# A change to a kernel

A Trainium2 kernel in raw Bass. Each change is traced through the code before it is run; then its result is given, and at the end why.

## The kernel

This version passes the check below. Parts that the changes do not touch are left out, as marked.

~~~python
import concourse.bass as bass
from concourse import mybir
from contextlib import ExitStack
F32, BF16, I32, U8 = mybir.dt.float32, mybir.dt.bfloat16, mybir.dt.int32, mybir.dt.uint8
ALU = mybir.AluOpType
ACT = mybir.ActivationFunctionType
AX = mybir.AxisListType
P = 128
NT = 16
BN = P * NT
GT = 8
ET = 8
HT = 4
D = 64
H = 128
DE = 32
EPS = 1e-5
# ... lines 18 to 23 stand in the diff
        self.nb = -(-nodes // BN) + 1
        self.nb += self.nb % 2
        self.tiles = self.nb * NT
        self.etiles = self.nb * ET
        assert self.etiles * P >= edges
        self.ix_columns = -(-self.etiles // IX) * IX
        self.rows = self.nb * BN
        assert nodes < self.rows - BN
        self.pad_node = (self.nb - 1) * BN
        self.wide = -(-(self.tiles + NT) // P) * P
def build(nc, z, a, out):
    ctx = ExitStack()
    NB = z.nb
    def sb(name, shape, dt=F32):
        return ctx.enter_context(nc.sbuf_tensor(name, shape, dt))
    def dram(name, shape, dt=F32):
        return nc.dram_tensor(name, shape, dt).ap()
    sets = [[ctx.enter_context(nc.semaphore(f"set{k}_{i}")) for i in range((78, 66)[k])] for k in range(2)]
    names, current = {}, [0]
    soft, base, first = {}, {}, [0]
# ... lines 44 to 46 left out
    def S(name):
        if name in POOL_DMAS:
            key = kept(name)
            if key not in soft:
                soft[key] = ctx.enter_context(nc.semaphore(key))
            return soft[key]
        if name not in names:
            names[name] = sets[current[0]][len(names)]
        return names[name]
# ... lines 56 to 63 left out
    def start_at_one(sp, semaphores):
        for s in semaphores:
            sp.sem_clear(s)
            sp.sem_inc(s, 1)
    def now(uses):
        return uses + (1 + first[0])
    def before(uses):
        return uses + first[0]
    def landed(name, uses, dmas=1):
        return uses * (16 * dmas) + (16 * dmas + since(name))
    s1_t, n1_t = dram("s1_t", [z.rows, H]), dram("n1_t", [z.rows, H])
    s2_t, n2_t = dram("s2_t", [z.rows, D]), dram("n2_t", [z.rows, D])
    x1_t, y1_t, y2_t = (dram(n, [z.rows, D]) for n in ("x1_t", "y1_t", "y2_t"))
# ... lines 77 to 97 stand in the diff
    w0 = sb("w0", [P, H])
    w1 = sb("w1", [P, 2 * H])
    w2 = sb("w2", [P, H])
    wg1, wg2, wi1, wi2 = (sb(n, [P, P]) for n in ("wg1", "wg2", "wi1", "wi2"))
    wm1 = sb("wm1", [P, H])
    wm1e = sb("wm1e", [P, H])
    wm2 = sb("wm2", [P, P])
    wu1, wu2 = sb("wu1", [P, H]), sb("wu2", [P, P])
    b0c, bg1c, bi1c, bm1c, bu1c = (sb(n, [P, 1]) for n in ("b0c", "bg1c", "bi1c", "bm1c", "bu1c"))
    b1r, b2r, bg2r, bi2r, bm2r, bu2r = (
        sb(n, [P, w]) for n, w in (("b1r", H), ("b2r", D), ("bg2r", D), ("bi2r", D), ("bm2r", D), ("bu2r", D)))
    ps_all = ctx.enter_context(nc.psum_tensor("ps_all", [P, 8 * 512], F32))
# ... lines 110 to 117 stand in the diff
    load_b = [work(f"load_b{u}", NT * D * 4) for u in range(2)]
    store_a = [work(f"store_a{u}", NT * H * 4) for u in range(2)]
    store_b = [work(f"store_b{u}", NT * H * 4) for u in range(2)]
# ... lines 121 to 124 left out
    bytes8 = [sb(f"bytes8_{u}", [P, HOT], U8) for u in range(2)]
# ... lines 126 to 128 left out
    def setup():
        pro = ExitStack()
        def tb(name, shape, dt=F32):
            return pro.enter_context(nc.sbuf_tensor(name, shape, dt))
# ... lines 133 to 135 left out
        def part(n, dt=I32):
            v = ring_i[:, used[0]:used[0] + n]
            used[0] += n
            assert used[0] <= RING_H
            return v if dt == I32 else v.bitcast(dt)
        src_i, dst_i, nxt_i = part(E), part(E), part(E)
        t_i, u_i, v_i = part(E), part(E), part(E)
        hi_f, lo_f, gt_f = part(E, F32), part(E, F32), part(E, F32)
# ... lines 144 to 161 stand in the diff
        NW = z.wide // P
        with nc.Block() as block:
            n_loads = [0]
            @block.sync
            def _(sp):
# ... lines 167 to 192 left out
                    load(b[0:D, :], col(n))
                    load(b[D:P, :], col(n))
                for b, n in ((b1r, "L0_gnn_b1"), (b2r, "L0_gnn_b2"), (bg2r, "L1_gnn_b2"), (bi2r, "L2_gnn_b2"),
# ... lines 196 to 220 stand in the diff
                pool.memset(tri[:, :], 1.0).then_inc(S("poolc"), 1)
                pool.wait_ge(S("poolc"), 1)
                pool.affine_select(out=tri[:, :], in_=tri[:, :], compare_op=ALU.is_gt, fill=0.0, base=0,
# ... lines 224 to 226 left out
                pool.affine_select(out=ident[:, :], in_=ident[:, :], compare_op=ALU.not_equal, fill=1.0, base=0,
                                   pattern=[[-1, P]], channel_multiplier=1).then_inc(S("poolc"), 1)
                pool.iota(iota_i[:, :], pattern=[[1, P]], base=0, channel_multiplier=0).then_inc(S("iotas"), 1)
# ... lines 230 to 236 stand in the diff
                        pool.wait_ge(S("winf"), c - 1)
                    for k, ix in enumerate((kw, kw2)):
                        pool.indirect_dma_start(
                            out=win_g[:, c % 2, k, :], out_offset=None, in_=a["dst_rows"],
                            in_offset=bass.IndirectOffsetOnAxis(ap=ix[:, c:c + 1], axis=0)).then_inc(S(f"wing{c % 2}"), 16)
            @block.vector
            def _(ve):
                k = [0]
                def step(ins):
                    k[0] += 1
                    ins.then_inc(S("chain"), 1)
                    ve.wait_ge(S("chain"), k[0])
                V = nc.vector
                for w in (wg1, wg2, wi1, wi2, wm1e, wm2, wu2):
                    last = V.memset(w[:, :], 0.0)
                last.then_inc(S("zeroed"), 1)
# ... lines 253 to 281 left out
                for s in range(steps):
                    if s >= 2:
                        ve.wait_ge(S("hist"), s - 1)
                    for d, v in enumerate((hi_f, lo_f)):
                        V.tensor_tensor(oh[:, s % 2, d, :, :],
                                        i32_f.unsqueeze(1).to_broadcast([P, CH, 32]),
                                        v[:, s * CH:(s + 1) * CH].unsqueeze(2).to_broadcast([P, CH, 32]),
                                        ALU.is_equal).then_inc(S("ohs"), 1)
                ve.wait_ge(S("hist"), steps)
                C, INC, EXC, ENDS, A, B, CC, DD = range(8)
                step(V.tensor_copy(sc[:, C, :], ps[0][0:32, 0:32]))
                step(V.tensor_tensor_scan(sc[:, INC, :], ones[0:32, :], sc[:, C, :], 0.0, ALU.mult, ALU.add))
                V.tensor_copy(sc[:, 10, 0:1], sc[:, INC, 31:32]).then_inc(S("tot"), 1)
                ve.wait_ge(S("rowp"), 1)
                step(V.tensor_copy(sc[:, 10, 1:2], ps[1][0:32, 0:1]))
                step(V.tensor_scalar(sc[:, ENDS, :], sc[:, INC, :], sc[:, 10, 1:2], None, ALU.add))
                step(V.tensor_tensor(sc[:, EXC, :], sc[:, ENDS, :], sc[:, C, :], ALU.subtract))
# ... lines 299 to 306 stand in the diff
                step(V.tensor_scalar(sc[:, CC, :], sc[:, DD, :], float(2 * ET - 2), None, ALU.is_gt))
                step(V.tensor_tensor(sc[:, B, :], sc[:, B, :], sc[:, CC, :], ALU.add))
                step(V.tensor_scalar(sc[:, CC, :], sc[:, DD, :], float(-ET), None, ALU.is_lt))
                step(V.tensor_tensor(sc[:, B, :], sc[:, B, :], sc[:, CC, :], ALU.add))
                step(V.tensor_scalar(sc[:, CC, :], sc[:, 11, :], float(z.tiles - NT), None, ALU.is_lt))
                step(V.tensor_tensor(sc[:, B, :], sc[:, B, :], sc[:, CC, :], ALU.mult))
                step(V.tensor_reduce(viol[0:32, 1:2], sc[:, B, :], AX.X, ALU.add))
                V.tensor_tensor(viol[:, 2:3], viol[:, 0:1], viol[:, 1:2], ALU.add).then_inc(S("viol"), 1)
# ... lines 315 to 336 stand in the diff
                for s in range(steps):
                    pe.wait_ge(S("ohs"), 2 * s + 2)
                    for k in range(CH):
                        last = pe.matmul(ps[0][0:32, 0:32], oh[:, s % 2, 0, k, :], oh[:, s % 2, 1, k, :],
                                         start=(s + k == 0), stop=(s == steps - 1 and k == CH - 1))
                    last.then_inc(S("hist"), 1)
                pe.wait_ge(S("tot"), 1)
                pe.wait_ge(S("poolc"), 4)
                pe.matmul(ps[1][0:32, 0:1], tri[:, :], sc[:, 10, 0:1], start=True, stop=True).then_inc(S("rowp"), 1)
                pe.wait_ge(S("viol"), 1)
                pe.matmul(ps[2][0:1, 0:1], viol[:, 2:3], ones[:, 0:1], start=True, stop=True).then_inc(S("violp"), 1)
                for c in range(NW):
# ... lines 349 to 355 stand in the diff
    g_rows, g_old = work("g_rows", H * 4), work("g_old", H * 4)
    g_new, g_same, g_low = work("g_new", H * 4), work("g_same", P * 4), work("g_low", P * 4)
    g_mask = sb("g_mask", [P, P])
    g_dst = sb("g_dst", [P, P], I32)
# ... lines 360 to 362 left out
    class General:
        def __init__(self, sums, width, table=None, direct=None):
            self.sums, self.width, self.table, self.direct = sums, width, table, direct
        def sync(self, sp):
            W = self.width
            sp.wait_ge(S("g_zero"), now(0))
            with sp.Fori(0, z.nb) as m:
                sp.dma_start(block_of(self.sums, m, W), store_a[0][:, 0:NT * W]).then_inc(S("g_cleared"), 16)
            def tile(m, t):
                k = m * ET + t
                sp.wait_ge(S("g_same"), before(k))
                sp.dma_start(g_dst[:, :], a["dst_rows"][bass.ds(k, 1), :].rearrange("o e -> (o e)").partition_broadcast(P)).then_inc(S("g_dst"), 16)
# ... lines 375 to 381 left out
        def gpsimd(self, pool):
            W = self.width
# ... lines 384 to 406 left out
        def vector(self, ve):
            W = self.width
# ... lines 409 to 415 left out
                def step(ins):
                    c[0] += 1
                    ins.then_inc(S("g_chain"), 1)
                    ve.wait_ge(S("g_chain"), before(k * 6 + c[0]))
# ... lines 420 to 434 left out
        def tensor(self, pe):
            W = self.width
# ... lines 437 to 458 left out
    def bodies(eng, body, by=2, behind=2):
# ... lines 460 to 465 left out
    def exists(m):
        return not isinstance(m, int) or m < NB
# ... lines 468 to 478 left out
    def gather_pool(pool, table, W, pitch, parts):
        def block(m, v, i, c):
            if v % 4 == 0:
                pool.wait_ge(S("ix"), landed("ix", c))
            if not isinstance(m, int) or m >= 2:
                pool.wait_ge(S(f"rows{v % 2}"), landed(f"rows{v % 2}", i - 1, ET))
            n = ET // len(parts)
            for k, summed in enumerate(parts):
# ... lines 487 to 489 left out
                for t in range(k * n, k * n + n):
                    at = v * ET + t
                    pool.indirect_dma_start(
                        out=slot_rows(at, W, pitch), out_offset=None, in_=table,
                        in_offset=bass.IndirectOffsetOnAxis(ap=ix_now[:, at:at + 1], axis=0)).then_inc(S(f"rows{v % 2}"), 16)
        for m in range(min(RB, NB)):
            block(m, m, m // 2, m // 4)
        n = max(NB - RB, 0) // RB
        if n:
            with pool.Fori(1, n + 1) as it:
                for v in range(RB):
# ... lines 501 to 532 stand in the diff
    def tiles3(ap, W=D):
        return ap.rearrange("p (j w) -> p j w", w=W)
    def per_node(table, m, q):
        return table[:, bass.ds(m * NT + q * GT, GT)].unsqueeze(2).to_broadcast([P, GT, D])
    def row(b, W=D, n=GT):
# ... lines 538 to 540 left out
    def norm_center(ve, m, pre, act_groups=()):
        V = nc.vector
        for q in range(2):
            ve.wait_ge(S(f"pre{q}"), now(m))
            V.tensor_reduce(stat[:, q, 0, :], tiles3(pre(q)), AX.X, ALU.add).then_inc(S(f"rs{q}"), 1)
        for q in range(2):
# ... lines 547 to 549 left out
            V.tensor_scalar(stat[:, q, 1, :], stat[:, q, 0, :], -1.0 / D, None, ALU.mult).then_inc(S(f"nm{q}"), 1)
# ... lines 551 to 555 left out
    def norm_square(act, m, q, pre, by_act=False, adds=False):
        A = nc.scalar
        if by_act:
            act.wait_ge(S(f"nm{q}"), now(m))
            for j in range(GT):
                last = A.activation(store_a[1][:, (NT + q * GT + j) * D:(NT + q * GT + j + 1) * D], pre(q)[:, j * D:(j + 1) * D], ACT.Square,
                                    bias=stat[:, q, 1, j:j + 1], accum_out=stat[:, q, 2, j:j + 1])
            last.then_inc(S(f"vs{q}"), 1)
        elif adds:
            act.wait_ge(S(f"xc{q}"), now(m))
            act.wait_ge(S(f"sd{q}"), before(m))
            for j in range(GT):
                last = A.activation(sq[q][:, j * D:(j + 1) * D], tmp[0][q][:, j * D:(j + 1) * D], ACT.Square,
# ... lines 569 to 578 left out
    def norm_apply(act, m, q, pre, to):
        act.wait_ge(S(f"shift{q}"), now(m))
        for j in range(GT):
            last = nc.scalar.activation(group(to, q)[:, j * D:(j + 1) * D], pre(q)[:, j * D:(j + 1) * D], ACT.Identity,
                                        bias=stat[:, q, 5, j:j + 1], scale=stat[:, q, 4, j:j + 1])
        last.then_inc(S(f"out{q}"), 1)
    def norm_var(ve, m, act_groups=()):
# ... lines 586 to 589 left out
    def norm_out(ve, m, to, act_groups=()):
        V = nc.vector
# ... lines 592 to 603 left out
    class Pass:
        ahead = 3
        double = True
        W = D
        pitch = D
# ... lines 609 to 625 left out
        def next_index(self, sp, m, i, v):
            if v % 4 == 2 and exists(m + 6):
                c = m // 4 if isinstance(m, int) else self.chunk
                for k in range(2):
                    name = f"{self.rows_signal}{k}"
                    sp.wait_ge(S(name), landed(name, i, self.rows_dmas))
                sp.wait_ge(S("ix"), landed("ix", c + 1, self.lists))
# ... lines 633 to 635 left out
        def sync_loop(self, sp, windows):
# ... lines 637 to 647 left out
            def next_inputs(m, u):
                if exists(m + 2):
                    for name in self.consumed:
                        sp.wait_ge(S(name), now(m))
                    self.load_block(sp, m + 2, u)
                    if not windows:
# ... lines 654 to 663 stand in the diff
                    self.sync_hot_first(sp, m, i, u)
                for table, buf, W, signals in self.stores:
                    for name in signals:
                        sp.wait_ge(S(name), now(m))
                    sp.dma_start(block_of(table, m, W), buf[u][:, 0:NT * W]).then_inc(S(f"put{u}"), 16)
# ... lines 669 to 687 left out
        def inputs_in(self, eng, i, u):
            eng.wait_ge(S(f"in{u}"), landed(f"in{u}", i, len(self.loads)))
        def stored(self, eng, i, u):
            eng.wait_ge(S(f"put{u}"), before(i * 16 * len(self.stores)))
        def sums_here(self, ve, m, i, u, q, windows):
            if windows:
                ve.wait_ge(S(f"agg{q}"), now(m))
# ... lines 695 to 702 stand in the diff
            return ps[q]
        def bank_free(self, pe, m, q):
            pe.wait_ge(S(f"mean{q}"), before(m))
        def collect(self, pe, m, i, u, q, places):
# ... lines 707 to 710 left out
            pe.wait_ge(S(f"hot{q}"), now(m))
            self.bank_free(pe, m, q)
            sums(pe, range(q * GT, q * GT + GT), lambda j, n: self.bank(u, q)[:, (j % GT) * D:(j % GT + n) * D],
                 D, self.hot_at(u), places).then_inc(S(f"agg{q}"), 1)
        def hot_at(self, u):
            return RING_D + u * HOT if self.double else RING_H
        hot_used = ("agg0", "agg1")
        from_kept = False
        tensor_behind = 2
        def hot(self, ve, m, u, q, windows):
            if windows and exists(m) and not self.from_kept:
# ... lines 722 to 728 stand in the diff
        def load_kept(self, sp, m, u):
            sp.dma_start(bytes8[u][:, :], kept_block(m)).then_inc(S(f"kept{u}"), 16)
        def load_kept_first(self, sp):
            for m in range(4):
                if m >= 2:
                    for q in range(2):
                        sp.wait_ge(S(f"hot{q}"), now(m - 2))
                self.load_kept(sp, m, m % 2)
        def load_kept_next(self, sp, m, u):
            if exists(m + 4):
                for q in range(2):
                    sp.wait_ge(S(f"hot{q}"), now(m + 2))
                self.load_kept(sp, m + 4, u)
        def widen_group(self, act, m, i, u, q, windows):
            if not windows or not exists(m):
                return
            act.wait_ge(S(f"kept{u}"), landed(f"kept{u}", i))
            if not isinstance(m, int) or m >= 2:
                act.wait_ge(S(self.hot_used[q]), before(m - 1))
            nc.scalar.activation(hot_matrices(self.hot_at(u), q), kept_matrices(u, q), ACT.Copy).then_inc(S(f"hot{q}"), 1)
# ... lines 749 to 811 left out
    def pair_transposes(pe, src, bank):
        for r in range(GT // 2):
            last = pe.transpose(bank[:, r * P:(r + 1) * P], src[:, r * P:(r + 1) * P], ident[:, :])
        return last
    def pair_products(pe, lhs, w, bank):
        for r in range(GT // 2):
            last = pe.matmul(bank[:, r * P:(r + 1) * P], lhs[:, r * P:(r + 1) * P], w[:, :], start=True, stop=True)
        return last
    class Sage2(Pass):
# ... lines 821 to 824 left out
            return ps[q + 6 * u]
        def bank_free(self, pe, m, q):
            if not isinstance(m, int) or m >= 2:
# ... lines 828 to 833 stand in the diff
        def load_kept_after(self, sp, back, m, u):
            for q in range(2):
                sp.wait_ge(S(f"hot{q}"), now(m - back))
# ... lines 837 to 842 left out
        def gather_in(self, ve, m, i, u, windows):
# ... lines 844 to 847 left out
            for q in range(2):
                agg = self.sums_here(ve, m, i, u, q, windows)
                ve.wait_ge(S(f"xc{q}"), before(m))
                V.tensor_tensor(tiles3(tmp[1][q][:, :]), tiles3(agg), per_node(invdeg, m, q), ALU.mult).then_inc(S(f"mean{q}"), 1)
# ... lines 852 to 966 left out
        def front(self, pe, m, i, u, windows, places=None):
# ... lines 968 to 984 left out
            self.front(pe, *later(m, i, u), windows, places)
    class Gcn2(Pass):
# ... lines 987 to 992 stand in the diff
            if not isinstance(m, int) or m >= 2:
                pe.wait_ge(S(f"mean{q}"), before(m - 1))
        def pre(self, u):
            return lambda q: (tmp[1], sq)[u][q][:, :]
        def take_block(self, ve, m, i, u, windows):
# ... lines 998 to 1005 left out
            for q in range(2):
                ve.wait_ge(S(f"mean{q}"), now(m))
                ve.wait_ge(S(f"out{q}"), before(m - 1) if exists_before(m) else before(0))
                V.tensor_tensor(tiles3(self.pre(u)(q)), tiles3(tmp[0][q][:, :]), per_node(dis, m, q), ALU.mult).then_inc(S(f"scaled{q}"), 1)
# ... lines 1010 to 1040 left out
                self.collect(pe, *later(m, i, u), 1, self.places(m + 1, 1))
            self.front(pe, *later(m, i, u), windows)
    class Gin(Pass):
# ... lines 1044 to 1049 stand in the diff
            self.inputs_in(ve, i, u)
            agg = self.sums_here(ve, m, i, u, q, windows)
            ve.wait_ge(S(f"tr{q}"), before(m))
            nc.vector.tensor_tensor(load_a[q][:, 0:GT * D], agg, group(load_b[u], q), ALU.add).then_inc(S(f"mean{q}"), 1)
        def vector(self, ve, m, i, u, windows):
# ... lines 1055 to 1057 left out
            for q in range(2):
                ve.wait_ge(S(f"mm{q}"), now(m))
                ve.wait_ge(S(f"out{q}"), before(m))
                V.tensor_tensor(tiles3(tmp[0][q][:, :]), tiles3(ps[6 + q]), row(bi2r), ALU.add).then_inc(S(f"sum{q}"), 1)
            for q in range(2):
                ve.wait_ge(S(f"last{q}"), now(m))
                V.scalar_tensor_tensor(tmp[1][q][:, :], group(load_b[u], q), 2.0, tmp[1][q][:, :], ALU.mult, ALU.add).then_inc(S(f"pre{q}"), 1)
# ... lines 1065 to 1123 left out
    CT = 4
    def tile_transposes(pe, src, bank):
        for r in range(CT):
            last = pe.transpose(bank[:, r * P:(r + 1) * P], src[:, r * P:(r + 1) * P], ident[:, :])
        return last
    def tile_products(pe, lhs, w, bank):
        for r in range(CT):
            last = pe.matmul(bank[:, r * P:(r + 1) * P], lhs[:, r * P:(r + 1) * P], w, start=True, stop=True)
        return last
    class Chunks(Pass):
# ... lines 1134 to 1140 stand in the diff
            if c == 0:
                self.rows_in(pe, i, u)
            if c % 2 == 0:
                pe.wait_ge(S(f"hot{c // 2}"), now(m))
            pe.wait_ge(S(f"mean{c}"), before(m))
            W = self.pitch
            sums(pe, range(c * CT, c * CT + CT), lambda j, n: ps[c][:, (j % CT) * W:(j % CT + n) * W],
                 W, self.hot_at(u), places).then_inc(S(f"agg{c}"), 1)
# ... lines 1149 to 1151 left out
        def tensor_loop(self, pe, windows):
# ... lines 1153 to 1156 left out
            bodies(pe, lambda m, i, u: self.tensor(pe, m, i, u, windows), by=TURN if windows else 2, behind=self.tensor_behind)
    class Sage0(Chunks):
        pitch = D + 1
        ahead = 2
# ... lines 1161 to 1166 stand in the diff
            if not exists(m):
                return
            V = nc.vector
            for c in (2 * q, 2 * q + 1):
                cols = lambda t: t[:, bass.ds(m * NT + c * CT, CT)]
                if windows:
                    ve.wait_ge(S(f"agg{c}"), now(m))
                    agg = tiles3(ps[c][:, 0:CT * (D + 1)], D + 1)
                    V.tensor_scalar(cols(deg).unsqueeze(2), agg[:, :, D:D + 1], 0.0, None, ALU.add).then_inc(S(f"deg{q}"), 1)
                    ve.wait_ge(S(f"deg{q}"), before(m * 2 + (c % 2 + 1)))
                    agg = agg[:, :, 0:D]
                else:
                    ve.wait_ge(S(f"sums{u}"), landed(f"sums{u}", i))
                    agg = tiles3(general_sums(u, D)[:, c * CT * D:(c + 1) * CT * D])
                V.tensor_scalar(stat[:, q, 0, 0:CT], cols(deg), 1.0, None, ALU.max).then_inc(S(f"least{q}"), 1)
                ve.wait_ge(S(f"least{q}"), before(m * 2 + (c % 2 + 1)))
                V.reciprocal(cols(invdeg), stat[:, q, 0, 0:CT]).then_inc(S(f"inv{q}"), 1)
                ve.wait_ge(S(f"inv{q}"), before(m * 2 + (c % 2 + 1)))
                ve.wait_ge(S(f"tr{c}"), before(m))
                V.tensor_tensor(tiles3(load_b[q][:, (c % 2) * CT * P:(c % 2 + 1) * CT * P], P)[:, :, D:P], agg,
                                cols(invdeg).unsqueeze(2).to_broadcast([P, CT, D]), ALU.mult).then_inc(S(f"mean{c}"), 1)
        def vector_loop(self, ve, windows):
# ... lines 1189 to 1195 stand in the diff
            V = nc.vector
            def own(c):
                ve.wait_ge(S(f"nmm{c}"), now(m))
                V.tensor_tensor(tiles3(store_a[u][:, c * 512:(c + 1) * 512], H), tiles3(ps[7], H), row(b1r, H, CT), ALU.add).then_inc(S(f"s1{c}"), 1)
# ... lines 1200 to 1208 left out
        def hot(self, ve, m, u, q, windows):
# ... lines 1210 to 1212 left out
        def narrow(self, act, m, i, u, q):
            act.wait_ge(S(f"hot{q}"), now(m))
            act.wait_ge(S(f"stow{u}"), before(i * 16))
            nc.scalar.activation(kept_matrices(u, q), hot_matrices(self.hot_at(u), q), ACT.Copy).then_inc(S(f"narrow{q}"), 1)
# ... lines 1217 to 1225 left out
        def scalar(self, act, m, i, u, windows):
            A = nc.scalar
# ... lines 1228 to 1294 left out
    class Sage1(Chunks):
        W = H
# ... lines 1297 to 1302 stand in the diff
        def take(self, ve, m, i, u, q, windows):
            if not exists(m):
                return
            self.inputs_in(ve, i, u)
            for c in (2 * q, 2 * q + 1):
# ... lines 1308 to 1310 left out
                else:
                    ve.wait_ge(S(f"sums{u}"), landed(f"sums{u}", i))
                    agg = general_sums(u, H)[:, c * 512:(c + 1) * 512]
                ve.wait_ge(S(f"tr{c}"), before(m))
                for r in range(CT):
                    last = nc.vector.scalar_tensor_tensor(
# ... lines 1317 to 1319 left out
                last.then_inc(S(f"mean{c}"), 1)
# ... lines 1321 to 1329 left out
        def scalar(self, act, m, i, u, windows):
            A = nc.scalar
# ... lines 1332 to 1363 left out
    class Messages(Pass):
        def emit(self):
            other = next_pass(self.number)
            gathered = store_a
            with nc.Block() as block:
# ... lines 1369 to 1402 left out
                def _(pool):
                    def general():
                        def body(m, v, c):
                            if v % 4 == 0:
                                pool.wait_ge(S("ix"), landed("ix", c, 2))
                            for h in range(2):
                                pool.wait_ge(S(f"tr{h}"), before(m))
                                gate(pool)
                                for t in range(HT):
                                    for k, ix in enumerate((ix_now, ix_dst)):
                                        to, at = t * P + k * D, v * ET + h * HT + t
# ... lines 1414 to 1468 left out
    class Update(Pass):
# ... lines 1470 to 1474 left out
        def pairs(self, u, h):
# ... lines 1476 to 1509 left out
        def gpsimd_windows(self, pool):
            def block(m, v, i, c):
# ... lines 1512 to 1519 left out
                for h in range(2):
                    for t in range(HT):
                        for k, ix in enumerate((ix_now, ix_dst)):
                            to, at = t * P + k * D, v * ET + h * HT + t
# ... lines 1524 to 1624 left out
        def turn(self, pe, kind, c, m, i, u, windows):
            n, s = self.use(kind, c, m), c % 2
            if kind == "m":
                pe.wait_ge(S(f"pair{u}"), landed(f"pair{u}", i + 1, 2 * ET))
                source = self.pairs(u, c)
            else:
                pe.wait_ge(S(f"mean{c // 2}"), now(m))
                pe.wait_ge(S(f"own{c // 2}"), now(m))
                source = load_a[c // 2][:, s * 512:(s + 1) * 512]
            self.wait_former(pe, "ev", kind, c, m, windows)
            tile_transposes(pe, source, ps[2 + s]).then_inc(S(f"{kind}tr{s}"), 1)
        def hidden(self, pe, kind, c, m, i, u, windows):
# ... lines 1637 to 1639 left out
            if kind == "m":
                pe.wait_ge(S(f"edges{u}"), landed(f"edges{u}", i + 1))
# ... lines 1642 to 1644 left out
                pe.matmul(ps[4 + s], wu1[:, :], tp[s][:, :], start=True, stop=True).then_inc(S(f"uhid{s}"), 1)
        def products(self, pe, kind, c, m, windows):
            n, s = self.use(kind, c, m), c % 2
# ... lines 1648 to 1661 stand in the diff
                 D, self.hot_at(u), places).then_inc(S(f"agg{q}"), 1)
        def tensor_loop(self, pe, windows):
            if windows:
# ... lines 1665 to 1674 left out
        def tensor(self, pe, m, i, u, windows):
            both = windows and exists(m + 2)
# ... lines 1677 to 1725 left out
                V.tensor_scalar(dis[:, :], above, 2.0, None, ALU.mult).then_inc(S("dis"), 1)
# ... lines 1727 to 1753 left out
                            nc.vector.tensor_scalar(deg[:, bass.ds(m * NT, NT)], tiles3(general_sums(0, D))[:, :, 0], 0.0, None, ALU.add).then_inc(S("deg"), 1)
# ... lines 1755 to 1764 left out
        Sage1(4, n1_t, General(sums2_t, H, table=n1_t)).emit()
        Sage2(5, n2_t, General(sums_t, D, table=n2_t)).emit()
        Gcn1(6, y1_t, General(sums_t, D, table=y1_t)).emit()
        Gcn2(7, y2_t, General(sums_t, D, table=y2_t)).emit()
        Gin(8, x2_t, General(sums_t, D, table=x2_t)).emit()
        Messages(9, x3_t, None).emit()
        Update(10, None, General(sums_t, D, direct=msg_t)).emit()
# ... lines 1772 to 1807 left out
~~~

## The check

Each version is built for the chip and then run in the instruction-level simulator with its race detector on. The run must end, and the outputs must be finite and agree with the reference within bounds. A version can fail by a data race, a semaphore race, a deadlock, NaN or inf, wrong values, a read of memory that it has not written, or a refusal by the build. The simulator fills memory that was never written with NaN and refuses most reads of bytes that still belong to an earlier tile. The race detector takes semaphore waits and drains, with what follows from them, as order. Queue order serves between TensorE's matmuls and transposes, except in the row-tile case below; on another engine it does not order a compute instruction's write after an earlier compute instruction's read, whatever the distance. It also counts as data races, when nothing orders them, two engines on one PSUM bank and 32-partition quadrant, reads included; two matmuls from different row tiles of one tiling mode into one bank and quadrant; and two Pool instructions in which different Q7 cores both read or both write the same 16 partitions, the cores being counted from each operand's start partition. A wait on an engine's compute instruction covers its earlier compute instructions. Most reads of SBUF or PSUM bytes last written under another tensor's name are refused, padding included.

## Change 1, to the kernel above

~~~diff
--- before.py
+++ after.py
@@ -18,6 +18,8 @@
 RB = 8
 RING = RB * ET
 IX = 4 * ET
+SKEWS = 4
+STEP = P // SKEWS
 class Sizes:
     def __init__(self, nodes, edges):
         self.nodes, self.edges = nodes, edges
@@ -77,21 +79,22 @@
     x2_t, x3_t = dram("x2_t", [z.rows, D]), dram("x3_t", [z.rows, D])
     msg_t = dram("msg_t", [z.etiles * P, D])
     sums_t, sums2_t = dram("sums_t", [z.rows, D]), dram("sums2_t", [z.rows, H])
-    hot_d = dram("hot_d", [z.nb * P, 2 * GT * NT * P // GT], U8)
+    hot_d = dram("hot_d", [z.nb * P, NT * P], U8)
     win_d = dram("win_d", [z.wide], I32)
-    slot_d = dram("slot_d", [2, z.wide], I32)
-    pref_d = dram("pref_d", [3, 32 * 32], I32)
+    slot_d = dram("slot_d", [3, z.wide], I32)
+    skew_d = dram("skew_d", [z.wide], I32)
+    pref_d = dram("pref_d", [5, 32 * 32], I32)
     def block_of(table, m, width):
         return table[bass.ds(m * BN, BN), :].rearrange("(p j) f -> p (j f)", p=P)
     src_ix = sb("src_ix", [P, z.ix_columns], I32)
     dst_ix = sb("dst_ix", [P, z.ix_columns], I32)
     dst_f = sb("dst_f", [P, z.etiles])
-    window = sb("window", [P, 2, z.wide])
-    slots = sb("slots", [1, 2, z.tiles], I32)
+    window = sb("window", [P, 3, z.wide])
+    slots = sb("slots", [1, 3, z.tiles], I32)
     flag = sb("flag", [1, 4], I32)
     deg = sb("deg", [P, z.tiles])
     invdeg = sb("invdeg", [P, z.tiles])
-    dis = sb("dis", [P, z.tiles])
+    dis = deg
     ident = sb("ident", [P, P])
     iota = sb("iota", [P, P])
     eps_c = sb("eps_c", [P, 1])
@@ -110,8 +113,8 @@
     ps = [ps_all[:, 512 * i:512 * (i + 1)] for i in range(8)]
     def work(name, bytes_):
         return sb(name, [P, bytes_ // 4])
-    HOT = 2 * 2 * GT * P
-    RING_D, RING_H = RING * (D + 1), RING * H
+    HOT = NT * P
+    RING_D, RING_H = SKEWS * RING * (D + 1), RING * H
     arena = sb("arena", [P, RING_D + 2 * HOT])
     ring = arena[:, 0:RING_H]
     load_a = [work(f"load_a{u}", NT * H * 4) for u in range(2)]
@@ -144,18 +147,21 @@
         i32_i = part(32)
         i32_f = part(32, F32)
         CH = 8
-        oh = tb("oh", [P, 2, 2, CH, 32], BF16)
+        oh = part(2 * CH * 32, BF16).rearrange("p (a b c d) -> p a b c d", a=2, b=2, c=CH)
         tri = tb("tri", [32, 32])
         ones = tb("ones", [P, 32])
-        sc = tb("sc", [32, 12, 32])
-        sc_i = tb("sc_i", [32, 6, 32], I32)
+        sc = part(12 * 32, F32)[0:32, :].rearrange("p (k n) -> p k n", k=12)
+        sc_i = part(8 * 32)[0:32, :].rearrange("p (k n) -> p k n", k=8)
         viol = tb("viol", [P, 4])
         kw = tb("kw", [P, z.wide // P], I32)
         kw2 = tb("kw2", [P, z.wide // P], I32)
         tid = tb("tid", [P, z.wide // P])
-        win_g = tb("win_g", [P, 2, 2, P], I32)
-        win_f = tb("win_f", [P, 2, 2, P])
-        iota_i = tb("iota_i", [P, P], I32)
+        skew = tb("skew", [P, z.wide // P], I32)
+        skew_f = tb("skew_f", [P, z.wide // P])
+        win_g = part(4 * P).rearrange("p (c k e) -> p c k e", c=2, k=2)
+        win_f = part(6 * P, F32).rearrange("p (c k e) -> p c k e", c=2, k=3)
+        upper, apart = part(P, F32), part(P, F32)
+        iota_i = part(P)
         tid_i = tb("tid_i", [P, z.wide // P], I32)
         zero_i = tb("zero_i", [1, 2 * NT], I32)
         steps = E // CH
@@ -196,25 +202,28 @@
                              (bm2r, "L3_gnn_mb2"), (bu2r, "L3_gnn_ub2")):
                     load(b[:, :], a[n].partition_broadcast(P))
                 sp.wait_ge(S("pref"), 1)
+                for k in range(5):
+                    sp.dma_start(pref_d[k, :].rearrange("(a b) -> a b", a=32), sc_i[:, 3 + k, :]).then_inc(S("tabs"), 16)
+                sp.wait_ge(S("tabs"), 80)
+                NR = z.tiles - NT
+                for table, k in ((win_d, 0), (skew_d, 4)):
+                    sp.dma_start(table[NT:z.tiles], pref_d[k, 0:NR]).then_inc(S("tabs2"), 16)
+                    sp.dma_start(table[0:NT].rearrange("(o n) -> o n", o=1), zero_i[:, 0:NT]).then_inc(S("tabs2"), 16)
                 for k in range(3):
-                    sp.dma_start(pref_d[k, :].rearrange("(a b) -> a b", a=32), sc_i[:, 3 + k, :]).then_inc(S("tabs"), 16)
-                sp.wait_ge(S("tabs"), 48)
-                NR = z.tiles - NT
-                sp.dma_start(win_d[NT:z.tiles], pref_d[0, 0:NR]).then_inc(S("tabs2"), 16)
-                sp.dma_start(win_d[0:NT].rearrange("(o n) -> o n", o=1), zero_i[:, 0:NT]).then_inc(S("tabs2"), 16)
-                for k in range(2):
                     sp.dma_start(slot_d[k, NT:z.tiles], pref_d[1 + k, 0:NR]).then_inc(S("tabs2"), 16)
                     sp.dma_start(slot_d[k:k + 1, 0:NT], zero_i[:, 0:NT]).then_inc(S("tabs2"), 16)
                 left = z.wide - z.tiles
                 for at in range(0, left, NT):
                     n = min(NT, left - at)
-                    sp.dma_start(win_d[z.tiles + at:z.tiles + at + n].rearrange("(o n) -> o n", o=1), zero_i[:, 0:n]).then_inc(S("tabs2"), 16)
-                sp.wait_ge(S("tabs2"), 16 * (6 + len(range(0, left, NT))))
-                for k in range(2):
+                    for table in (win_d, skew_d):
+                        sp.dma_start(table[z.tiles + at:z.tiles + at + n].rearrange("(o n) -> o n", o=1), zero_i[:, 0:n]).then_inc(S("tabs2"), 16)
+                sp.wait_ge(S("tabs2"), 16 * (10 + 2 * len(range(0, left, NT))))
+                for k in range(3):
                     sp.dma_start(slots[:, k, :], slot_d[k:k + 1, 0:z.tiles]).then_inc(S("tabs3"), 16)
                 with nc.allow_non_contiguous_dma(reason="a table of a few hundred numbers, once"):
                     sp.dma_start(kw[:, :], win_d.rearrange("(c p) -> p c", p=P)).then_inc(S("tabs4"), 16)
-                sp.wait_ge(S("tabs3"), 32)
+                    sp.dma_start(skew[:, :], skew_d.rearrange("(c p) -> p c", p=P)).then_inc(S("tabs4"), 16)
+                sp.wait_ge(S("tabs3"), 48)
                 sp.wait_ge(S("weights"), 16 * n_loads[0])
             @block.gpsimd
             def _(pool):
@@ -230,7 +239,7 @@
                 pool.iota(i32_i, pattern=[[1, 32]], base=0, channel_multiplier=0).then_inc(S("iotas"), 1)
                 pool.iota(sc_i[:, 0, :], pattern=[[1, 32]], base=0, channel_multiplier=32).then_inc(S("iotas"), 1)
                 pool.iota(tid_i[:, :], pattern=[[P, NW]], base=0, channel_multiplier=1).then_inc(S("iotas"), 1)
-                pool.wait_ge(S("tabs4"), 16)
+                pool.wait_ge(S("tabs4"), 32)
                 pool.wait_ge(S("kw2"), 1)
                 for c in range(NW):
                     if c >= 2:
@@ -299,8 +308,13 @@
                 step(V.tensor_copy(sc_i[:, 1, :], sc[:, EXC, :]))
                 step(V.tensor_scalar(sc_i[:, 3, :], sc_i[:, 1, :], 7, None, ALU.logical_shift_right))
                 step(V.tensor_copy(sc[:, A, :], sc_i[:, 3, :]))
-                step(V.tensor_scalar(sc[:, B, :], sc[:, A, :], float(P), float(2 * P), ALU.mult, ALU.add))
+                step(V.tensor_scalar(sc_i[:, 2, :], sc_i[:, 1, :], 5, None, ALU.logical_shift_right))
+                step(V.tensor_copy(sc[:, 8, :], sc_i[:, 2, :]))
+                step(V.tensor_scalar(sc[:, B, :], sc[:, 8, :], float(STEP), float(P), ALU.mult, ALU.add))
                 step(V.tensor_tensor(sc[:, B, :], sc[:, ENDS, :], sc[:, B, :], ALU.is_gt))
+                step(V.tensor_scalar(sc_i[:, 2, :], sc_i[:, 2, :], SKEWS - 1, None, ALU.bitwise_and))
+                step(V.tensor_scalar(sc_i[:, 7, :], sc_i[:, 2, :], 5, None, ALU.logical_shift_left))
+                step(V.tensor_scalar(sc_i[:, 6, :], sc_i[:, 2, :], 6, None, ALU.logical_shift_left))
                 step(V.tensor_scalar(sc_i[:, 1, :], sc_i[:, 0, :], 4, 3, ALU.logical_shift_right, ALU.logical_shift_left))
                 step(V.tensor_copy(sc[:, CC, :], sc_i[:, 1, :]))
                 step(V.tensor_tensor(sc[:, DD, :], sc[:, A, :], sc[:, CC, :], ALU.subtract))
@@ -315,22 +329,28 @@
                 step(V.tensor_scalar(sc_i[:, 1, :], sc_i[:, 3, :], 1.0, None, ALU.add))
                 step(V.tensor_scalar(sc_i[:, 4, :], sc_i[:, 3, :], RING - 1, None, ALU.bitwise_and))
                 step(V.tensor_scalar(sc_i[:, 5, :], sc_i[:, 1, :], RING - 1, None, ALU.bitwise_and))
+                step(V.tensor_tensor(sc_i[:, 6, :], sc_i[:, 6, :], sc_i[:, 4, :], ALU.add))
                 step(V.tensor_scalar(sc[:, A, :], sc[:, A, :], float(z.etiles - 1), None, ALU.min))
                 V.tensor_copy(sc_i[:, 3, :], sc[:, A, :]).then_inc(S("pref"), 1)
                 ve.wait_ge(S("violp"), 1)
                 step(V.tensor_scalar(sc[0:1, CC, 0:1], ps[2][0:1, 0:1], 1.0, None, ALU.min))
                 step(V.tensor_copy(flag[0:1, 0:1], sc[0:1, CC, 0:1]))
-                ve.wait_ge(S("tabs4"), 16)
+                ve.wait_ge(S("tabs4"), 32)
                 V.tensor_scalar(kw2[:, :], kw[:, :], 1.0, None, ALU.add).then_inc(S("kw2"), 1)
+                step(V.tensor_copy(skew_f[:, :], skew[:, :]))
                 for c in range(NW):
                     ve.wait_ge(S(f"wing{c % 2}"), 32 * (c // 2 + 1))
                     if c >= 2:
                         ve.wait_ge(S("wint"), c - 1)
-                    V.tensor_scalar(win_f[:, c % 2, :, :], win_g[:, c % 2, :, :], tid[:, c:c + 1], None,
-                                    ALU.add).then_inc(S("winf"), 1)
+                    step(V.tensor_scalar(win_f[:, c % 2, 0:2, :], win_g[:, c % 2, :, :], tid[:, c:c + 1], None, ALU.add))
+                    step(V.tensor_scalar(upper, iota[:, :], skew_f[:, c:c + 1], None, ALU.is_ge))
+                    step(V.tensor_tensor(apart, win_f[:, c % 2, 0, :], win_f[:, c % 2, 1, :], ALU.subtract))
+                    step(V.tensor_tensor(apart, apart, upper, ALU.mult))
+                    step(V.tensor_tensor(win_f[:, c % 2, 2, :], apart, win_f[:, c % 2, 1, :], ALU.add))
+                    ve.sem_inc(S("winf"), 1)
                     ve.wait_ge(S("wint"), c + 1)
                     V.tensor_copy(window[:, :, c * P:(c + 1) * P],
-                                  ps[4 + c % 2][:, 0:2 * P].rearrange("p (k t) -> p k t", k=2)).then_inc(S("wins"), 1)
+                                  ps[4 + c % 2][:, 0:3 * P].rearrange("p (k t) -> p k t", k=3)).then_inc(S("wins"), 1)
                 ve.wait_ge(S("wins"), NW)
             @block.tensor
             def _(pe):
@@ -349,7 +369,7 @@
                     pe.wait_ge(S("winf"), c + 1)
                     if c >= 2:
                         pe.wait_ge(S("wins"), c - 1)
-                    for k in range(2):
+                    for k in range(3):
                         last = pe.transpose(ps[4 + c % 2][:, k * P:(k + 1) * P], win_f[:, c % 2, k, :], ident[:, :])
                     last.then_inc(S("wint"), 1)
         pro.close()
@@ -501,32 +521,43 @@
                     block(it * RB + v, v, it * (RB // 2) + v // 2, it * 2 + v // 4)
         for m in range((n + 1) * RB, NB):
             block(m, m % RB, m // 2, m // 4)
-    def hot_matrices(at, q):
-        return arena[:, at:at + HOT].rearrange("p (q k j n) -> p q k j n", q=2, k=2, j=GT)[:, q]
-    def one_hots(ve, m, q, at):
+    def hot_matrices(at, q, pairs=False):
+        if pairs:
+            return arena[:, at:at + 2 * HOT].rearrange("p (q k j n) -> p q k j n", q=2, k=2, j=GT)[:, q]
+        return arena[:, at:at + HOT].rearrange("p (q j n) -> p q j n", q=2, j=GT)[:, q]
+    def one_hots(ve, m, q, at, pairs=False):
         V = nc.vector
-        V.tensor_tensor(hot_matrices(at, q),
-                        iota[:, :].unsqueeze(1).unsqueeze(1).to_broadcast([P, 2, GT, P]),
-                        window[:, :, bass.ds(m * NT + q * GT, GT)].unsqueeze(3).to_broadcast([P, 2, GT, P]),
-                        ALU.is_equal).then_inc(S(f"hot{q}"), 1)
+        if pairs:
+            V.tensor_tensor(hot_matrices(at, q, True),
+                            iota[:, :].unsqueeze(1).unsqueeze(1).to_broadcast([P, 2, GT, P]),
+                            window[:, 0:2, bass.ds(m * NT + q * GT, GT)].unsqueeze(3).to_broadcast([P, 2, GT, P]),
+                            ALU.is_equal).then_inc(S(f"hot{q}"), 1)
+        else:
+            V.tensor_tensor(hot_matrices(at, q),
+                            iota[:, :].unsqueeze(1).to_broadcast([P, GT, P]),
+                            window[:, 2, bass.ds(m * NT + q * GT, GT)].unsqueeze(2).to_broadcast([P, GT, P]),
+                            ALU.is_equal).then_inc(S(f"hot{q}"), 1)
     def kept_matrices(u, q):
-        return bytes8[u][:, :].rearrange("p (q k j n) -> p q k j n", q=2, k=2, j=GT)[:, q]
+        return bytes8[u][:, :].rearrange("p (q j n) -> p q j n", q=2, j=GT)[:, q]
     def kept_block(m):
         return hot_d[bass.ds(m * P, P), :]
-    def places_of(m, tiles):
+    def places_of(m, tiles, pairs=False):
         return [nc.values_load_multi_w_load_instructions(
-            slots[0:1, k, bass.ds(m * NT + tiles[0], len(tiles))], engines=(mybir.EngineType.PE,), min_val=0, max_val=RING - 1,
-            skip_runtime_bounds_check_because="the table holds remainders by RING")[1] for k in range(2)]
+            slots[0:1, k, bass.ds(m * NT + tiles[0], len(tiles))], engines=(mybir.EngineType.PE,), min_val=0,
+            max_val=(RING if pairs else SKEWS * RING) - 1,
+            skip_runtime_bounds_check_because="the table holds remainders by RING, and which of the skewed rings")[1]
+            for k in ((0, 1) if pairs else (2,))]
     def sums(pe, tiles, out, W, at, places):
-        first = tiles[0]
+        first, n = tiles[0], len(places)
         def both(ap):
             return ap.rearrange("p (o w) -> p o w", o=1).to_broadcast([P, 2, W])
         for j in tiles:
-            for k in range(2):
-                rows = ring[:, bass.ds(places[k][j - first] * W, W)]
+            for k in range(n):
+                rows = arena[:, bass.ds(places[k][j - first] * W, W)]
                 wide = W == D and j % GT < GT - 1
-                last = pe.matmul(out(j, 2) if wide else out(j, 1), hot_matrices(at, j // GT)[:, k, j % GT, :],
-                                 both(rows) if wide else rows, start=(k == 0), stop=(k == 1))
+                hot = hot_matrices(at, j // GT, True)[:, k, j % GT, :] if n == 2 else hot_matrices(at, j // GT)[:, j % GT, :]
+                last = pe.matmul(out(j, 2) if wide else out(j, 1), hot,
+                                 both(rows) if wide else rows, start=(k == 0), stop=(k == n - 1))
         return last
     def group(ap, q, W=D):
         return ap[:, q * GT * W:(q + 1) * GT * W]
@@ -654,10 +685,18 @@
                         self.load_sums(sp, m + 2, u)
             for m in range(self.inputs_ahead):
                 next_inputs(m, m % 2)
+            if windows:
+                for m in range(2):
+                    self.skewed(sp, m, m // 2, m % 2)
             if windows and self.from_kept:
                 self.load_kept_last(sp)
+            if windows:
+                for m in range(2, self.skew_lead):
+                    self.skewed(sp, m, m // 2, m % 2)
             def body(m, i, u, v):
                 if windows:
+                    to = (u + self.skew_lead) % 2
+                    self.skewed(sp, m + self.skew_lead, i + (u + self.skew_lead - to) // 2, to)
                     self.sync_rows(sp, m, i, u, v)
                 next_inputs(m + self.inputs_ahead, (u + self.inputs_ahead) % 2)
                 if windows:
@@ -695,8 +734,25 @@
                 return self.bank(u, q)[:, 0:GT * D]
             ve.wait_ge(S(f"sums{u}"), landed(f"sums{u}", i))
             return group(general_sums(u, D), q)
+        two_windows = False
+        skew_lead = 2
+        SKEW_DMAS = 3 * (SKEWS - 1)
         def rows_in(self, pe, i, u):
-            pe.wait_ge(S(f"rows{u}"), landed(f"rows{u}", i, ET))
+            pe.wait_ge(S(f"skew{u}"), landed(f"skew{u}", i, self.SKEW_DMAS))
+        def rows_landed(self, sp, m, i, u):
+            sp.wait_ge(S(f"rows{u}"), landed(f"rows{u}", i, ET))
+        def skewed(self, sp, m, i, u):
+            if self.two_windows or not exists(m):
+                return
+            self.rows_landed(sp, m, i, u)
+            W, at = self.pitch, (m % RB) * ET
+            last = (at + (RING - 1)) % RING
+            def ring_of(k, slot, n):
+                return bass.ds((slot + k * RING) * W, n * W)
+            for k in range(1, SKEWS):
+                low = k * STEP
+                for a, b, to, source, n in ((low, P, at, at, ET), (0, low, at, at + 1, ET - 1), (0, low, last, at, 1)):
+                    sp.dma_start(arena[a:b, ring_of(k, to, n)], arena[a:b, ring_of(0, source, n)]).then_inc(S(f"skew{u}"), 16)
         def places(self, m, q):
             return places_of(m, range(q * GT, q * GT + GT)) if exists(m) else None
         def bank(self, u, q):
@@ -722,7 +778,7 @@
                 back = 2 if self.double else 1
                 if not isinstance(m, int) or m >= back:
                     ve.wait_ge(S(self.hot_used[q]), before(m + (1 - back)))
-                one_hots(ve, m, q, self.hot_at(u))
+                one_hots(ve, m, q, self.hot_at(u), self.two_windows)
         def hots(self, ve, m, u, windows):
             for q in range(2):
                 self.hot(ve, m, u, q, windows)
@@ -828,6 +884,7 @@
                 pe.wait_ge(S(f"mean{q}"), before(m - 1))
         inputs_ahead = 1
         tensor_behind = 4
+        skew_lead = 4
         from_kept = True
         def load_kept_last(self, sp):
             self.load_kept_after(sp, 2, 4, 0)
@@ -987,6 +1044,7 @@
         loads = ((y2_t, load_a, D), (x1_t, load_b, D))
         stores = ((x2_t, store_a, D, ("out0", "out1")),)
         consumed = ("mean0", "mean1", "sum0", "sum1")
+        skew_lead = 3
         def bank(self, u, q):
             return ps[q + 6 * u]
         def bank_free(self, pe, m, q):
@@ -1044,6 +1102,7 @@
         loads = ((x2_t, load_b, D),)
         stores = ((x3_t, store_a, D, ("out0", "out1")),)
         consumed = ("pre0", "pre1")
+        skew_lead = 3
         def take(self, ve, m, i, u, q, windows):
             if not exists(m):
                 return
@@ -1134,7 +1193,7 @@
         parts = ("agg0", "agg1", "agg2", "agg3")
         hot_used = ("agg1", "agg3")
         def places(self, m, c):
-            return places_of(m, range(c * CT, c * CT + CT)) if exists(m) else None
+            return places_of(m, range(c * CT, c * CT + CT), self.two_windows) if exists(m) else None
         def collect_chunk(self, pe, m, i, u, c, places):
             if not exists(m):
                 return
@@ -1161,6 +1220,10 @@
         loads = (None,)
         stores = ((s1_t, store_a, H, ("s13",)), (n1_t, store_b, H, ("n13",)))
         consumed = ("hid3",)
+        def rows_landed(self, sp, m, i, u):
+            if isinstance(m, int) and m == 0:
+                sp.wait_ge(S("zeros"), before(3))
+            super().rows_landed(sp, m, i, u)
         def load_block(self, sp, m, u):
             sp.dma_start(load_a[u][0:D, :], a["x_cols"][:, bass.ds(m * BN, BN)]).then_inc(S(f"in{u}"), 16)
         def take(self, ve, m, i, u, q, windows):
@@ -1189,7 +1252,7 @@
             for q in range(2):
                 nc.vector.memset(load_b[q][:, :], 0.0).then_inc(S("zeros"), 1)
             if windows:
-                nc.vector.memset(tiles3(ring[:, 0:RING * (D + 1)], D + 1)[:, :, D:D + 1], 1.0).then_inc(S("zeros"), 1)
+                nc.vector.memset(tiles3(arena[:, 0:RING_D], D + 1)[:, :, D:D + 1], 1.0).then_inc(S("zeros"), 1)
             ve.wait_ge(S("zeros"), before(3 if windows else 2))
             super().vector_loop(ve, windows)
         def vector(self, ve, m, i, u, windows):
@@ -1297,6 +1360,9 @@
         pitch = H
         ahead = 2
         double = False
+        two_windows = True
+        def rows_in(self, pe, i, u):
+            pe.wait_ge(S(f"rows{u}"), landed(f"rows{u}", i, ET))
         loads = ((s1_t, load_a, H),)
         stores = ((s2_t, store_a, D, ("s23",)), (n2_t, store_b, D, ("n23",)))
         consumed = ("mean3",)
@@ -1648,14 +1714,14 @@
             pe.wait_ge(S(f"{kind}rel{s}"), now(n))
             self.wait_former(pe, "sum", kind, c, m, windows)
             tile_products(pe, tq[s], (wm2 if kind == "m" else wu2)[:, :], ps[6 + s]).then_inc(S(f"{kind}mm{s}"), 1)
-        def rows_in(self, pe, m):
+        def rows_landed(self, sp, m, i, u):
             for h in range(2):
-                pe.wait_ge(S(f"msum{h}"), now(m))
+                sp.wait_ge(S(f"msum{h}"), now(m))
         def collect(self, pe, m, i, u, q, places):
             if not exists(m):
                 return
             if q == 0:
-                self.rows_in(pe, m)
+                self.rows_in(pe, i, u)
             pe.wait_ge(S(f"hot{q}"), now(m))
             pe.wait_ge(S(f"mean{q}"), before(m))
             sums(pe, range(q * GT, q * GT + GT), lambda j, n: ps[q][:, (j % GT) * D:(j % GT + n) * D],
~~~

### Trace

1. Hunks in order.
 - Constants: `SKEWS = 4`, `STEP = 32`.
 - Tables: `hot_d` is halved, `slot_d` and `window` get a third row, `skew_d` is new, `pref_d` gets five rows, and `dis = deg`.
 - Arena: `HOT` becomes 2048, `RING_D` becomes 4·64·65 = 16640.
 - Setup buffers: `oh`, `sc`, `sc_i`, `win_g`, `win_f`, `iota_i` move into ring parts; `skew`, `skew_f`, `upper`, `apart` are new.
 - Setup sync: `tabs` 80, `tabs2` 10+2n, `tabs3` 48, `tabs4` 32.
 - Setup vector: skew values, fit test, third window. Setup PE: three transposes into bank 4 or 5.
 - Helpers: single or paired one-hots, and one or two matmuls per node tile.
 - `sync_loop`: `skewed` in the prologue and in the body. `Pass`: `rows_in` now waits for `skew{u}`. `skew_lead` is 2, 3 or 4.
 - Chunks, Sage0, Sage1 and Update get overrides.

2. Do the setup counts agree? `tabs` has 5 DMAs, 80. `tabs2` has 2·2 for win and skew, 3·2 for slots, and two per leftover piece: 10+2n. `tabs3` has 3 DMAs, 48. `tabs4` has 2, 32, and both the Pool and vector waits were raised to 32. All four match.

3. Are the skew tables right? Take EXC = 300. `sc_i[3]` = 2, EXC>>5 = 9, and the fit limit is 9·32+128 = 416. The skew is 9&3 = 1, row 7 is 32, and row 6 is 64 plus the slot 2 = 66. `slot_d[2]` takes `pref_d[3]`, which is row 6; `skew_d` takes `pref_d[4]`, which is row 7. The window is edges 288 to 415, which contains 300 and ends at the limit. Rows 6 and 7 are stepped before `pref` is raised. Values and indices agree.

4. Is the third window right? Partition is the node tile, free index is the edge position. `upper` is 1 for position ≥ skew, so the result is window 0 there and window 1 below. For skew 32, positions 32..127 use tile A and 0..31 use tile A+1. Every operation is a `step`, so the final `ve.sem_inc(S("winf"), 1)` follows a wait on the last write. The PE writes 3·128 = 384 columns, within the 512 of a bank, and `wins` guards reuse. This place is sound.

5. Do the copies build that arrangement? For at = 0, k = 1, low = 32: partitions 32..127 of slots 0..7 come from slots 0..7; partitions 0..31 of slots 0..6 come from slots 1..7; partitions 0..31 of slot 63 come from slot 0. For block 1, at = 8 and last = 7, which completes slot 7. The fit test bounds DD to -8..14. After the shift by NT, node block m sees A from 8m-16 to 8m+6, so slot 8m+7, still incomplete, is not read by block m. The highest ring index is (63+192)·65+65 = 16640, the end of `RING_D`. No hole or overrun appears.

6. Does arena reuse fit? Sage1 puts hots at 8192 and needs 4096 floats, ending at 12288, below 20736. Double passes put them at 16640 and 18688, each 2048 long. `oh` as part has 512 words = 1024 bf16 = 2·2·8·32. The arena grows by 33,536 bytes per partition; other sizes depend on nodes, so the total cannot be formed. `used[0]` is guarded by its assert, but the value of E is left out.

7. Is the ones column ordered for Sage0? The skew DMAs read all 65 columns of ring 0. `rows_landed` at block 0 waits for `zeros` at `before(3)`, and three memsets raise it. The rings 1..3 are memset by that same instruction before the copies write. The zeros wait closes it.

8. Could skew copies of block m overwrite what the PE still reads? They wait for all gathers of block m, and gather reuse waits for `summed` signals of older blocks on lines left out. Slot 8m-1 is above block m-1's limit 8m-2. Nothing printed contradicts order here.

9. Who orders the increments of `skew{u}`? One block gives 3·3 = 9 DMAs, 144. The PE waits `landed(f"skew{u}", i, self.SKEW_DMAS)`: 144 plus the pass's start for block 0, 288 for block 2. Blocks 0 and 2 share `skew0`. Sage0 has lead 2, and its printed parts show no other lead. The prologue runs `for m in range(2): self.skewed(...)`, and the second loop is `range(2, 2)`, empty. The next printed act is body 0, whose first statement is `self.skewed(sp, 2, 1, 0)`.

10. Does some wait between them imply block 0's nine DMAs are complete? The sync engine waits only on `rows1` for block 1 and `rows0` for block 2 (`rows_landed`). The pool reaches block 2 after waiting `rows0` for block 0's gathers; those are gathers, not skew copies. A gather's wait on an `agg` is for slot reuse; those lines are left out, but block 2 uses slots 16..23, which no earlier block of the pass used. `load_kept_last` runs only with `from_kept`; Sage0, which creates the kept matrices with `narrow`, is not shown to set it. `next_inputs` in the prologue precedes the skew copies, and in the body follows them. So block 2's nine DMAs can be in flight with block 0's.

11. Does that matter to the wait? With 18 DMAs raising `skew0`, 144 can be reached from block 2's increments while a copy of block 0 is still unfinished. The Trainium skill's DMA page says completion is not FIFO per issuing engine, and that two DMAs in flight on one semaphore can let the earlier wait pass too soon. Being on the same sync queue therefore gives no order of these increments. The PE's block 0 wait can be met by different increments, and its reads of rings 1..3 are then unordered too. Contrast the pool, which waits `landed(f"rows{v % 2}", i - 1, ET)` before reusing `rows`.

12. Other passes: Sage2 with lead 4 issues blocks 2 and 3 after `load_kept_after(sp, 2, 4, 0)`, which waits for hot of block 2; the widening of block 2 waits for agg of block 0. That chain does close block 0's copies there, but Sage0 has no such printed chain. Update with lead 2 waits only `msum` before its copies, with the same exposure unless a left-out wait helps.

13. Remaining: `dis = deg` makes the degree-to-scale computation in place. Its intermediate lines are left out; Sage1 and later are shown using `invdeg` and `dis`. Sage1 overrides `rows_in` back to `rows{u}` and skips `skewed` by `two_windows`. Update's collect now calls `rows_in(pe, i, u)`, a matching signature.

14. Weighing: the arithmetic, tables and ranges hold. The first fault expected is the reused `skew0` in Sage0, where block 2's increments can meet the wait for block 0's. The forecast is a semaphore race report, with residual doubt about lines left out and the total space.

Verdict before the run: it fails with a semaphore race (chance of passing: 32 in 100).

### Result

The version failed with a semaphore race.

~~~text
SemaphoreRace: SP (I-2265) increments semaphore 116:set0_16 from 145 to 161 and is not ordered after PE (I-5297)'s wait for it >= 145, which can be met by SP (I-2206) (incremented it to 17), SP (I-2207) (incremented it to 33), SP (I-2208) (incremented it to 49), SP (I-2209) (incremented it to 65), SP (I-2210) (incremented it to 81), SP (I-2211) (incremented it to 97), SP (I-2212) (incremented it to 113), SP (I-2213) (incremented it to 129), SP (I-2214) (incremented it to 145) and also by SP (I-2207) (incremented it to 33), SP (I-2208) (incremented it to 49), SP (I-2209) (incremented it to 65), SP (I-2210) (incremented it to 81), SP (I-2211) (incremented it to 97), SP (I-2212) (incremented it to 113), SP (I-2213) (incremented it to 129), SP (I-2214) (incremented it to 145) and this update: on hardware the wait may pass after either.
~~~

## Trying a fix

Steps 9 to 11 found it: PE's wait on `set0_16` for 145 counts SP's I-2206 to I-2214; I-2265 is ordered after neither. `skewed` must wait for the same parity's previous nine copies before issuing more; placed there, it covers every pass and lead.

~~~diff
--- before.py
+++ after.py
@@ -745,4 +745,6 @@
             if self.two_windows or not exists(m):
                 return
+            if not isinstance(m, int) or m >= 2:
+                sp.wait_ge(S(f"skew{u}"), landed(f"skew{u}", i - 1, self.SKEW_DMAS))
             self.rows_landed(sp, m, i, u)
             W, at = self.pitch, (m % RB) * ET
~~~

For block 2 the sync engine now waits for 145 on `skew0`, so the increment to 161 follows all nine that PE counted. Later blocks repeat this at steps of 144. The wait needs only copies already issued, so it adds no deadlock by itself. Risks are a hidden fault in later passes, likely Update's `msum` order or arena reuse, which left-out lines decide; these leave a moderate doubt. Chance of passing: 72 in 100.

The patched version deadlocked.

~~~text
DeadlockException: Deadlock detected!
simulate(): machine quiescent with 5 timeline(s) still parked — deadlock:
  The program has branches, so an instruction said to be still to come may never run.
  Core 0: DVE is stuck at I-14778 (EventSemaphore, just before kernel.py:910): set1_30 (Sem208) is 1 and must be >= 2. PE I-16037 (Matmult, kernel.py:559) would add 1, but comes 16 instructions after I-15981, where PE is stuck; 25 more instructions would add to it.
  Core 0: PE is stuck at I-15981 (EventSemaphore, just before kernel.py:559): set1_22 (Sem200) is 1 and must be >= 145. SP I-13042 (DMACopy, kernel.py:757) would add 16, but comes 3 instructions after I-13038, where SP is stuck; 89 more instructions would add to it.
[cut]
~~~

### A second try, on top of the first

The semaphore race is gone; a deadlock it hid now shows. The message is cut before SP's wait. By the line count, 910 is the `mean` operation of `gather_in` in Sage2: DVE waits for 2 on `set1_30`, likely `agg0`. PE waits for 145 on `set1_22`, block 0's `skew0`. SP, at I-13038, stands before the first copy, I-13042. Sage2 has `inputs_ahead = 1`, so the prologue runs `next_inputs(0, 0)` first, and it waits for Sage2's `consumed`, likely `pre0` and `pre1`, of block 0. Those need the sums, and the sums need copies that the change placed after that call. All prologue copies must precede it. Copies of blocks 2 and 3 need only gathers, so one loop over `skew_lead` serves every pass.

~~~diff
--- before.py
+++ after.py
@@ -684,14 +684,11 @@
                     if not windows:
                         self.load_sums(sp, m + 2, u)
+            if windows:
+                for m in range(self.skew_lead):
+                    self.skewed(sp, m, m // 2, m % 2)
             for m in range(self.inputs_ahead):
                 next_inputs(m, m % 2)
-            if windows:
-                for m in range(2):
-                    self.skewed(sp, m, m // 2, m % 2)
             if windows and self.from_kept:
                 self.load_kept_last(sp)
-            if windows:
-                for m in range(2, self.skew_lead):
-                    self.skewed(sp, m, m // 2, m % 2)
             def body(m, i, u, v):
                 if windows:
~~~

The copies now wait only for gathered rows and their own predecessors, so block 0's sums can run before `next_inputs(0, 0)` asks for their use. In the bodies the copies run at least two blocks ahead, before the waits on `consumed`. The copy counts do not change. What remains is a hidden fault in a later pass, most likely Update, whose copies wait for `msum` and whose own loop is left out. Chance of passing: 70 in 100.

The patched version passed the check.

The run confirms both patches together in the simulator; the patched version was not run on a chip. The wait alone was the first try, which ended in the deadlock. The patch cures both faults; it gives up overlap between same-parity copies.

"wait only for gathered rows and their own predecessors" is false: Update waits for `msum`, Sage0 also for `zeros`. "need only gathers" omits the added wait. "All prologue copies must precede it" is more than was shown: the message shows only that PE lacked block 0's copies. Which wait held SP is inferred, because the message is cut and Sage2's `consumed` is left out.

## Why change 1 failed

The message reports an increment that could also meet a wait and is not ordered after it. Such an increment is safe when it is ordered after the wait, or after the increments that the wait counted; here neither held. Before the change PE waited for `rows`, and the pool waited for the previous gathers of that parity before it raised `rows` again.

The second fault has its own rule: an engine that waits for a consumer's signal must first have issued what that consumer needs from it. Before the change the pool issued the gathers, so SP's prologue wait could not hold them back.

A chip can be harmed: the Trainium skill's page on DMA says that DMAs sharing a semaphore in flight can satisfy a wait before the earlier one has landed, so PE may read stale rows in rings 1 to 3. The failing version was not run on a chip.

The trace in hindsight. Steps 9 to 11 decided the first fault and hold.

Step 13 is false in "Sage1 and later are shown using `invdeg` and `dis`": the printed uses of `invdeg` are in Sage0 and Sage2, `dis` is read in Gcn2 and written near the end of the listing, and neither appears in Sage1's printed lines. Step 8's "They wait for all gathers of block m" does not hold for Update, whose `rows_landed` waits for `msum`, as step 12 says. Step 10 notes that `next_inputs` in the prologue precedes the skew copies, but does not ask whether its `consumed` waits depend on those copies; the run after the first patch deadlocked, and the run with the copies moved ahead passed.

Steps 6, 8, 12 and 13 rested partly on left-out lines. The patched version makes the same table, range and arena changes, which settles them for the simulator. Step 12's doubt about Update is covered by the same wait in `skewed`.

To carry over. When a change adds DMAs that raise a semaphore again, check that each later increment that could meet an earlier wait is ordered after that wait or after the increments that it counted. With two alternating semaphores, block m's DMAs must follow the landing of block m - 2's or the consumer's wait on them; a wait for the DMAs' source data does not by itself give that. Check also that no earlier wait of the issuer needs what those DMAs deliver.
